# A change to a kernel

A Trainium2 kernel in raw Bass. Each change is traced through the code before it is run; then its result is given, and at the end why.

## The inputs

The reference program's inputs, by name, type and shape:

~~~text
x: float32 [8, 256, 512]
ctx_2048: float32 [8, 256, 512]
mask_BxS2_bk0: bool [8, 256]
L0_attn_q_weight: float32 [512, 512]
L0_attn_k_weight: float32 [512, 512]
L0_attn_v_weight: float32 [512, 512]
L0_attn_o_weight: float32 [512, 512]
L0_attn_q_bias: float32 [512]
L0_attn_k_bias: float32 [512]
L0_attn_v_bias: float32 [512]
L0_attn_o_bias: float32 [512]
L0_ffn_Wg: float32 [1408, 512]
L0_ffn_Wu: float32 [1408, 512]
L0_ffn_Wd: float32 [512, 1408]
L0_ffn_Wr: float32 [8, 512]
L0_ffn_Ag: float32 [8, 16, 512]
L0_ffn_Bg: float32 [8, 1408, 16]
L0_ffn_Au: float32 [8, 16, 512]
L0_ffn_Bu: float32 [8, 1408, 16]
L0_ffn_Ad: float32 [8, 16, 1408]
L0_ffn_Bd: float32 [8, 512, 16]
L1_attn_Wq: float32 [512, 512]
L1_attn_bq: float32 [512]
L1_attn_Wk: float32 [512, 512]
L1_attn_bk: float32 [512]
L1_attn_Wv: float32 [512, 512]
L1_attn_bv: float32 [512]
L1_attn_Wo: float32 [512, 512]
L1_attn_bo: float32 [512]
L1_xattn_ssm_kernel: float32 [32, 512]
L1_xattn_D: float32 [32]
L1_ffn_w1: float32 [2048, 512]
L1_ffn_b1: float32 [2048]
L1_ffn_ln_g: float32 [2048]
L1_ffn_ln_b: float32 [2048]
L1_ffn_w2: float32 [512, 2048]
L1_ffn_b2: float32 [512]
~~~

## The kernel

This version passes the check below. Parts that the changes do not touch are left out, as marked.

~~~python
from contextlib import ExitStack
import numpy as np
import concourse.bass as bass
from concourse import mybir
F32 = mybir.dt.float32
F32R = mybir.dt.float32r
BF16 = mybir.dt.bfloat16
ALU = mybir.AluOpType
ACT = mybir.ActivationFunctionType
AX = mybir.AxisListType
P = 128
B, T, D = 8, 256, 512
N = B * T
KT = D // P
CHUNK = 64
NC = N // CHUNK
# ... lines 17 to 19 left out
ROUND = 12582912.0
EPS = 1e-5
HEADS0, HD0 = 32, 16
GROUPS1, HD1 = 8, 64
DFF, FT = 1408, 11
E_, R_ = 8, 16
INNER, IT = 2048, 16
SH, SD = 32, 8
TB = T // P
class Chain:
    def __init__(self, engine, sem, i=None, per=0):
        self.engine, self.sem, self.i, self.per, self.n = engine, sem, i, per, 0
    def step(self, instruction):
        instruction.then_inc(self.sem, 1)
        self.n += 1
        self.engine.wait_ge(self.sem, self.n if self.i is None else self.i * self.per + self.n)
    def close(self):
        assert self.i is None or self.n == self.per, (self.n, self.per)
class Maker:
    def __init__(self, nc, ctx):
        self.nc, self.ctx = nc, ctx
    def sb(self, name, shape, dt=F32, side="left"):
        return self.ctx.enter_context(self.nc.sbuf_tensor(name, shape, dt, side=side))
    def ps(self, name, shape, dt=F32):
        return self.ctx.enter_context(self.nc.psum_tensor(name, shape, dt))
# ... lines 45 to 55 left out
        mk = Maker(nc, ctx)
# ... lines 57 to 74 left out
        peak = mk.sb("a0_peak", [NC, 1])
# ... lines 76 to 79 left out
        turned = [mk.ps(f"a0_tp{i}", [P, 512]) for i in range(2)]
# ... lines 81 to 86 left out
        s_ = {n: sem(f"a0_{n}") for n in names}
# ... lines 88 to 309 left out
def attention0_core(nc, io, sem, keep):
    HALF = HEADS0 // 2
    SLOTS = HALF // 2
    NS = 2 * B
    RING = 3
    STEPS = range(-4, NS + 2)
# ... lines 316 to 320 left out
    ring_at, turn_at = {}, {}
# ... lines 322 to 343 left out
        mk = Maker(nc, ctx)
# ... lines 345 to 364 left out
        v_turned, back_turned, turn_read = sem("a1_v_turned"), sem("a1_back_turned"), sem("a1_turn_read")
# ... lines 366 to 611 left out
    pool.tensor_tensor(stats[:, n, 9:10], stats[:, n, 8:9], keep["neghalf"][:, :], ALU.pow).then_inc(root_ready, 1)
def attention0_finish(nc, io, sem, keep):
    NT = N // P
    RING, RR = 4, 8
    SPAN = KT * NC
    held = ExitStack()
# ... lines 618 to 620 left out
        mk = Maker(nc, ctx)
        wide = mk.sb("a2_wide", [P, KT, D])
        beta = mk.sb("a2_beta", [P, KT])
        winv = mk.sb("a2_winv", [P, KT])
# ... lines 625 to 631 left out
        peak = mk.sb("a2_peak", [NC, 1])
# ... lines 633 to 648 left out
        stats = mk.sb("a2_stats", [P, NT, 10])
# ... lines 650 to 655 left out
        s_ = {n: sem(f"a2_{n}") for n in names}
# ... lines 657 to 697 left out
                            pool.tensor_tensor(stats[:, n, 9:10], stats[:, n, 8:9], keep["neghalf"][:, :], ALU.pow
                                               ).then_inc(s_["root_steps"], 1)
# ... lines 700 to 721 left out
                dve.tensor_scalar(pdiag[:, :], keep["ident"][0:NC, 0:NC], peak[:, :], None, ALU.mult).then_inc(s_["pdiag_ready"], 1)
# ... lines 723 to 746 left out
                ch.step(dve.tensor_tensor(tdiag[:, :], tinv[0:NC, :], keep["ident"][0:NC, 0:NC], ALU.mult))
# ... lines 748 to 852 left out
        mk = Maker(nc, ctx)
        keep["rows1"] = {}
        own = dict(keep, ws=mk.sb("ws", [P, 4 * KT]), unit=mk.sb("unit", [P, NC]),
                   cb=mk.sb("cb", [P, 3, KT, NC]), wt=mk.sb("wt", [P, 4, KT, D], BF16),
                   quant=mk.sb("quant", [P, KT, N], BF16), cf=mk.sb("cf", [P, KT, N]),
                   mx=mk.sb("mx", [P, KT, NC]), mn=mk.sb("mn", [P, KT, NC]),
                   factor=mk.sb("a1_factor", [P, 3, KT, NC]),
                   ks=[mk.sb(f"a1_ks{n}", [P, HEADS0 // 2, T], F32R) for n in range(2)],
# ... lines 861 to 866 left out
    mk = Maker(nc, ctx)
    keep = dict(ident=mk.sb("ident", [P, P]), identb=mk.sb("identb", [P, P], BF16),
                neghalf=mk.sb("neghalf", [P, 1]))
# ... lines 870 to 882 left out
def cross_attention(nc, io, sem, keep):
    NT = N // P
# ... lines 885 to 889 left out
    held = ExitStack()
    fix = Maker(nc, held)
    keep["experts"] = own = dict(
        held=held, wg=[fix.sb(f"f_wg{h}", [P, KT, DFF], F32R) for h in range(2)],
# ... lines 894 to 902 left out
    with keep["rows1"]["held"], ExitStack() as ctx:
        mk = Maker(nc, ctx)
# ... lines 905 to 917 left out
        stats = mk.sb("c_stats", [P, NT, 10])
# ... lines 919 to 928 left out
        s_ = {n: sem(f"c_{n}") for n in names}
# ... lines 930 to 943 left out
        with nc.Block() as block:
# ... lines 945 to 1034 left out
            def _(act):
                for s in range(NT + 6):
# ... lines 1037 to 1044 left out
                    if 0 <= n < NT:
# ... lines 1046 to 1048 left out
                        act.activation(prob[:, n % 2, :], score[:, n % 2, :], ACT.Exp, bias=negmax[:, n:n + 1],
                                       accum_out=rowsum[:, n:n + 1]).then_inc(s_["exp_done"], 1)
# ... lines 1051 to 1116 left out
def expert_feedforward(nc, io, sem, keep):
    ER = E_ * R_
    SCALING = 2.0
    NS = B * FT
# ... lines 1121 to 1126 left out
    for step in range(-1, B + 1):
# ... lines 1128 to 1134 left out
    own = keep["experts"]
    wg, wu, wa, ad, bd, wr = (own[n] for n in ("wg", "wu", "wa", "ad", "bd", "wr"))
    with own["held"], ExitStack() as ctx:
        mk = Maker(nc, ctx)
# ... lines 1139 to 1150 left out
        peak = mk.sb("f_peak", [P, TB])
# ... lines 1152 to 1157 left out
        stats = mk.sb("f_stats", [P, TB, 10])
# ... lines 1159 to 1170 left out
        s_ = {n: sem(f"f_{n}") for n in names}
# ... lines 1172 to 1175 left out
        def rows(name, b):
            return io[name][b * T:(b + 1) * T, :].rearrange("(n p) f -> p n f", p=P)
        with nc.Block() as block:
# ... lines 1179 to 1333 left out
            def _(act):
# ... lines 1335 to 1370 left out
                def silu(t, j):
                    n, i = t - j, INDEX[t, j]
                    act.wait_ge(gu_done[j], n + 1)
                    if i >= 2:
                        act.wait_ge(s_["hid_ready"], i - 1)
                    act.activation(gate[:, i % 2, :], gu[n % 3][:, 0, :], ACT.Silu).then_inc(s_["gate_ready"], 1)
# ... lines 1377 to 1593 left out
def attention1(nc, io, sem, keep):
    G = GROUPS1
    PR = G // 2
    RING = 4
    XT = 4
    STEPS = range(-2, B)
# ... lines 1600 to 1602 left out
    held = ExitStack()
    fix = Maker(nc, held)
    wmean, winv = fix.sb("g_wmean", [P, 2]), fix.sb("g_winv", [P, 2])
# ... lines 1606 to 1614 left out
    for step in STEPS:
# ... lines 1616 to 1618 left out
    with ExitStack() as ctx:
        mk = Maker(nc, ctx)
# ... lines 1621 to 1628 left out
        high = mk.sb("d_high", [P, 2, 2, KT, T], F32R)
# ... lines 1630 to 1641 left out
        stats = mk.sb("d_stats", [P, B, TB, 8])
# ... lines 1643 to 1653 left out
        s_ = {n: sem(f"d_{n}") for n in names}
# ... lines 1655 to 1660 left out
        with nc.Block() as block:
# ... lines 1662 to 1739 left out
                            pool.tensor_tensor(stats[:, b, q, 1:2], stats[:, b, q, 0:1], keep["neghalf"][:, :], ALU.pow
                                               ).then_inc(s_["root_ready"], 1)
            @block.tensor
            def _(pe):
# ... lines 1744 to 1777 left out
                def scores(b, pr):
# ... lines 1779 to 1781 left out
                    for q in range(TB):
                        cols = slice(q * P, (q + 1) * P)
                        for m, (qs, ks) in enumerate(((high, high), (high, low), (low, high))):
                            for e in range(2):
                                rows = slice(e * HD1, (e + 1) * HD1)
# ... lines 1787 to 1790 left out
                def turned_scores(b, pr):
# ... lines 1792 to 1796 left out
                    for t in range(TB):
                        cols = slice(t * P, (t + 1) * P)
                        for m, (ks, qs) in enumerate(((high, high), (low, high), (high, low))):
                            for e in range(2):
                                rows = slice(e * HD1, (e + 1) * HD1)
                                pe.matmul(st[:, e, t, :], ks[rows, b % 2, 1, pr, cols], qs[rows, b % 2, 0, pr, :],
                                          start=(m == 0), stop=False)
                        for e in range(2):
                            rows = slice(e * HD1, (e + 1) * HD1)
# ... lines 1806 to 1868 left out
            def _(act):
# ... lines 1870 to 1872 left out
                def high_part(b, wi, half):
                    n = ring_at["qk"[wi] + str(half), b]
                    act.wait_ge(s_["ring_done"], n + 1)
                    for f in range(2):
                        o = half * 2 + f
                        act.activation(high[:, b % 2, wi, o, :], ring[n % RING][:, f * T:(f + 1) * T], ACT.Identity,
                                       bias=beta[:, wi, o:o + 1]).then_inc(s_["high_done"], 1)
# ... lines 1880 to 1890 left out
                def scale_piece(c):
                    act.wait_ge(s_["winv_ready"], 2)
                    act.wait_ge(got_w[c % 2], 16 * (PIECES // 2 + c // 2 + 1))
                    act.activation(wraw[:, c % 2, :], wraw[:, c % 2, :], ACT.Identity, scale=winv[:, c // KT:c // KT + 1],
                                   bias=offset[:, 0:1]).then_inc(s_["w_scaled"], 1)
# ... lines 1896 to 1946 left out
            def _(dve):
# ... lines 1948 to 2006 left out
                dve.tensor_tensor(which[:, :], keep["ident"][:, 0:PR], keep["ident"][:, HD1:HD1 + PR], ALU.add
                                  ).then_inc(s_["made"], 1)
# ... lines 2009 to 2013 left out
                for step in STEPS:
# ... lines 2015 to 2064 left out
                    if nxt:
                        n = ring_at["max", step + 1]
                        dve.wait_ge(s_["ring_done"], n + 1)
                        dve.tensor_copy(nmaxT[:, :], ring[n % RING][:, 0:T]).then_inc(s_["ring_read"], 1)
# ... lines 2069 to 2072 left out
                normal(B - 1, 1)
# ... lines 2074 to 2079 stand in the diff
    WIDE = SD + SD // 2
# ... lines 2081 to 2084 left out
    RING = 4
# ... lines 2086 to 2091 stand in the diff
        cx = mk.sb("e_cx", [P, CR, KT, B, 2, WIDE])
# ... lines 2093 to 2095 left out
        kv = mk.sb("e_kv", [P, 2, KT, B, COLS])
# ... lines 2097 to 2108 stand in the diff
        got_x = [sem(f"e_got_x{u}") for u in range(4)]
        def every(h, first, diagonals, length):
            at = cx[:, h // 2 % CR, 0, :, h % 2, first:]
            return bass.AP(tensor=at.tensor, offset=at.offset, ap=[at.ap[0], [2 * WIDE, KT * B], [1, diagonals], [1, length]])
        def query(t, h, first, step, diagonals, length):
            at = qx[:, h // 2 % QR, t, :, h % 2, first:]
            return bass.AP(tensor=at.tensor, offset=at.offset, ap=[at.ap[0], [2 * WIDE, B], [step, diagonals], [1, length]])
        def own(u, t):
# ... lines 2117 to 2124 left out
        with nc.Block() as block:
            @block.sync
            def _(sp):
# ... lines 2128 to 2139 left out
                def tokens(n):
# ... lines 2141 to 2152 stand in the diff
                def sums(h):
# ... lines 2154 to 2161 left out
                def root(n):
# ... lines 2163 to 2166 left out
                    pool.tensor_tensor(stats[:, n, 4:5], stats[:, n, 3:4], keep["neghalf"][:, :], ALU.pow
                                       ).then_inc(s_["root_made"], 1)
                    pool.wait_ge(s_["root_made"], n + 1)
                    pool.tensor_tensor(stats[:, n, 5:6], stats[:, n, 1:2], stats[:, n, 4:5], ALU.mult
                                       ).then_inc(s_["root_ready"], 1)
                for n in range(NT):
# ... lines 2173 to 2178 stand in the diff
            @block.scalar
            def _(act):
# ... lines 2181 to 2204 left out
                def wraps(h):
                    act.wait_ge(s_["z_ready"], (h + 1) * KT)
                    for d in range(1, FAR + 1):
                        plane = planes[:, h % 2, :, HALF + d, :, :]
                        act.activation(plane[:, :, :, 0:d], plane[:, :, :, SD:SD + d], ACT.Copy).then_inc(s_["z_wrapped"], 1)
                def square(n):
                    act.wait_ge(s_["mean_ready"], n + 1)
                    act.activation(junk[:, n % 2, :], rows[:, n, :], ACT.Square, bias=stats[:, n, 1:2],
# ... lines 2213 to 2219 stand in the diff
                queries(0)
                for n in range(NT):
                    if n + 1 < NT:
                        widen(n + 1)
                        put(2 * n + 2)
                        queries(n + 1)
                    wraps(2 * n)
                    if n + 1 < NT:
                        put(2 * n + 3)
                    wraps(2 * n + 1)
                    if n >= 1:
# ... lines 2231 to 2236 stand in the diff
            @block.tensor
            def _(pe):
                def turn_x(n):
# ... lines 2240 to 2242 left out
                    for k in range(KT):
                        last = pe.transpose(px[:, k * P:(k + 1) * P], rows[:, n, k * P:(k + 1) * P], keep["ident"][:, :])
                    last.then_inc(s_["x_turned"], 1)
                def turn_z(n):
# ... lines 2247 to 2252 stand in the diff
                    last.then_inc(s_["z_turned"], 1)
# ... lines 2254 to 2266 left out
                for n in range(NT):
                    convolve(2 * n)
                    if n == 0:
# ... lines 2270 to 2278 stand in the diff
                def products(h):
# ... lines 2280 to 2290 left out
                def weigh(h):
# ... lines 2292 to 2296 left out
                    for t in range(KT):
# ... lines 2298 to 2304 left out
                        dve.tensor_tensor(moved(u, t), y[:, :, 1:1 + FAR, :], query(t, h, 0, 0, FAR, SD), ALU.mult
                                          ).then_inc(s_["z_ready"], 1)
                def add(n):
                    dve.wait_ge(s_["z_turned"], n + 1)
                    x = rows[:, n, :]
# ... lines 2310 to 2319 stand in the diff
                    if n >= 1:
                        add(n - 1)
                add(NT - 1)
# ... lines 2323 to 2334 stand in the diff
        return t if 0 <= t < NT else None
    def group_at(s, lead):
        t = s + lead
# ... lines 2338 to 2389 stand in the diff
        s_ = {n: sem(f"g_{n}") for n in names}
        stored = sem("g_stored")
        def tiles(g):
            return slice(g * GT, (g + 1) * GT)
# ... lines 2394 to 2408 stand in the diff
                sp.wait_ge(stored, 16 * NT)
            @block.gpsimd
            def _(pool):
                ch = Chain(pool, s_["ms_steps"])
                def root(row, n, length, done):
                    ch.step(pool.tensor_scalar(row[:, n + 1:n + 2], row[:, n:n + 1], 1.0 / length, EPS, ALU.mult, ALU.add))
                    pool.tensor_tensor(row[:, n + 2:n + 3], row[:, n + 1:n + 2], keep["neghalf"][:, :], ALU.pow).then_inc(done, 1)
# ... lines 2416 to 2432 stand in the diff
                        pool.wait_ge(s_["ssq2"], t + 1)
                        root(row2[:, t, :], 0, INNER, s_["root2"])
                    t = tile_at(s, 4)
                    if t is not None:
                        pool.wait_ge(s_["var1"], t + 1)
                        root(hs[:, t, :], 2, INNER, s_["hroot"])
                    t = tile_at(s, 7)
                    if t is not None:
                        pool.wait_ge(s_["var_ready"], t + 1)
                        root(stats[:, t, :], 7, 1.0, s_["root_ready"])
# ... lines 2443 to 2449 stand in the diff
                    act.activation(ha[:, t % 3, :], p1[:, :], ACT.Silu, scale=back1[:, t:t + 1]).then_inc(s_["silu_done"], 1)
# ... lines 2451 to 2469 stand in the diff
                        act.wait_ge(s_["shifted"], t + 1)
                        act.activation(junk[:, 1, :], hc[:, t % 4, :], ACT.Square, accum_out=row2[:, t, 0:1]).then_inc(s_["ssq2"], 1)
                    t = tile_at(s, 4)
                    if t is not None:
                        act.wait_ge(s_["mean_ready"], t + 1)
# ... lines 2475 to 2486 stand in the diff
                            act.wait_ge(s_["out_done"], t - 1)
                        for n in range(KT):
                            act.wait_ge(s_["q2_turned"], t * KT + n + 1)
                            act.activation(q2f[:, t % 2, n * 4:(n + 1) * 4, :], pq2[n % 2][:, :].rearrange("p (j t) -> p j t", t=P),
                                           ACT.Identity, bias=minus[:, :]).then_inc(s_["q2f_ready"], 1)
                    g = group_at(s, 1)
# ... lines 2493 to 2499 stand in the diff
                def claim(item):
                    n = turn_at[item]
                    if n >= 1:
                        pe.wait_ge(s_["turn_read"], n)
                def turn_second(t, first, last):
                    if first == 0:
                        pe.wait_ge(s_["q2_ready"], t + 1)
                    for n in range(first, last):
                        if t * KT + n >= 2:
                            pe.wait_ge(s_["q2f_ready"], t * KT + n - 1)
                        for i in range(4):
                            j = n * 4 + i
                            block = pe.transpose(pq2[n % 2][:, i * P:(i + 1) * P], hc[:, t % 4, j * P:(j + 1) * P],
                                                 keep["ident"][:, :])
# ... lines 2514 to 2521 stand in the diff
                        last.then_inc(s_["turned"], 1)
                    t = tile_at(s, 7)
                    if t is not None:
# ... lines 2525 to 2532 stand in the diff
                    t = tile_at(s, 6)
# ... lines 2534 to 2560 stand in the diff
                        last.then_inc(s_["turned"], 1)
            @block.vector
            def _(dve):
                xs, ys, tails = Chain(dve, s_["x_steps"]), Chain(dve, s_["y_steps"]), Chain(dve, s_["tail_steps"])
# ... lines 2565 to 2612 stand in the diff
                        dve.wait_ge(s_["gelu_done"], t + 1)
                        dve.tensor_scalar(hs[:, t, 1:2], hs[:, t, 0:1], -1.0 / INNER, None, ALU.mult).then_inc(s_["mean_ready"], 1)
                    t = tile_at(s, 8)
                    if t is not None:
                        x = xt[:, t, :]
                        dve.wait_ge(s_["root_ready"], t + 1)
                        dve.tensor_scalar(x, x, stats[:, t, 6:7], stats[:, t, 9:10], ALU.subtract, ALU.mult
# ... lines 2620 to 2635 stand in the diff
                                                 ).then_inc(s_["gained"], 1)
                    t = tile_at(s, 5)
                    if t is not None:
# ... lines 2639 to 2646 left out
                        dve.scalar_tensor_tensor(x, pout[:, :], row2[:, t, 6:7], x, ALU.mult, ALU.add).then_inc(s_["added"], 1)
# ... lines 2648 to 2651 left out
                    if t is not None:
# ... lines 2653 to 2656 left out
                        dve.tensor_scalar(y, y, row[:, 7:8], ROUND, ALU.mult, ALU.add).then_inc(s_["q2_ready"], 1)
# ... lines 2658 to 2667 stand in the diff
    cont = np.ascontiguousarray
    x = a["x"].reshape(N, D)
    ctx = a["ctx_2048"].reshape(N, D)
# ... lines 2671 to 2700 left out
def program(nc, io, stages=STAGES):
    with ExitStack() as ctx:
        keep = constants(nc, ctx)
# ... lines 2704 to 2715 left out
    arrays, io = {}, {}
    for name, a in layouts(inputs).items():
        arrays[f"in_{name}"] = a
        io[name] = nc.dram_tensor(f"in_{name}", a.shape, mybir.dt.from_np(a.dtype), kind="ExternalInput").ap()
    for name, (shape, dt) in SCRATCH.items():
        io[name] = nc.dram_tensor(name, shape, dt, kind="Internal").ap()
# ... lines 2722 to 2725 left out
~~~

## The check

Each version is built for the chip and then run in the instruction-level simulator with its race detector on. The run must end, and the outputs must be finite and agree with the reference within bounds. A version can fail by a data race, a semaphore race, a deadlock, NaN or inf, wrong values, a read of memory that it has not written, or a refusal by the build. The simulator fills memory that was never written with NaN and refuses most reads of bytes that still belong to an earlier tile. The race detector takes semaphore waits and drains, with what follows from them, as order. Queue order serves between TensorE's matmuls and transposes, except in the row-tile case below; on another engine it does not order a compute instruction's write after an earlier compute instruction's read, whatever the distance. It also counts as data races, when nothing orders them, two engines on one PSUM bank and 32-partition quadrant, reads included; two matmuls from different row tiles of one tiling mode into one bank and quadrant; and two Pool instructions in which different Q7 cores both read or both write the same 16 partitions, the cores being counted from each operand's start partition. A wait on an engine's compute instruction covers its earlier compute instructions. Most reads of SBUF or PSUM bytes last written under another tensor's name are refused, padding included.

## Change 1, to the kernel above

~~~diff
--- before.py
+++ after.py
@@ -2074,6 +2074,50 @@
 STAGES.append(attention1)
 def by_heads(ap, n):
     return ap.rearrange("(b h i) f -> h b i f", b=B, i=2 * SD)[n]
+GT = 4
+def ternary_early(nc, held):
+    fix, g = Maker(nc, held), {}
+    nt = N // P
+    g["w1"] = fix.sb("g_w1", [P, KT, INNER], BF16)
+    g["w2"] = fix.sb("g_w2", [P, IT, D], BF16)
+    g["bpart"] = fix.sb("g_bpart", [4, INNER], F32R)
+    g["gain"], g["shift"] = fix.sb("g_gain", [P, INNER]), fix.sb("g_shift", [P, INNER])
+    g["b2"] = fix.sb("g_b2", [P, D])
+    g["wfac"], g["takes"], g["minus"] = fix.sb("g_wfac", [P, 1]), fix.sb("g_takes", [4, 2]), fix.sb("g_minus", [P, 1])
+    g["xq"] = fix.sb("g_xq", [P, 2, D])
+    g["junk_x"] = fix.sb("g_junk_x", [P, GT, D], BF16)
+    g["q1f"] = fix.sb("g_q1f", [P, 2, KT, P], BF16)
+    for name in ("ssq", "peak", "meansq", "xroot", "top", "back1", "fore1", "inv1", "lift"):
+        g[name] = fix.sb(f"g_{name}", [P, nt])
+    g["lhigh"] = fix.sb("g_lhigh", [P, nt], F32R)
+    g["lcols"] = fix.sb("g_lcols", [P, nt, 4])
+    g["lrows"] = fix.sb("g_lrows", [4, 2, GT * P], F32R)
+    g["p1"] = fix.ps("g_p1", [P, INNER])
+    return g
+def group_scales(dve, xs, g, wmean, of, fore_ready, lift_ready):
+    xs.step(dve.tensor_tensor(g["top"][:, of], g["peak"][:, of], g["xroot"][:, of], ALU.mult))
+    xs.step(dve.tensor_scalar(g["top"][:, of], g["top"][:, of], 1e-5, None, ALU.max))
+    dve.tensor_scalar(g["back1"][:, of], g["top"][:, of], 1 / 127.0, wmean[:, 0:1], ALU.mult, ALU.mult).then_inc(xs.sem, 1)
+    xs.n += 1
+    xs.step(dve.reciprocal(g["inv1"][:, of], g["top"][:, of]))
+    dve.scalar_tensor_tensor(g["fore1"][:, of], g["inv1"][:, of], 127.0, g["xroot"][:, of], ALU.mult, ALU.mult).then_inc(fore_ready, 1)
+    xs.step(dve.tensor_scalar(g["lift"][:, of], g["inv1"][:, of], g["wfac"][:, :], None, ALU.mult))
+    xs.step(dve.tensor_copy(g["lhigh"][:, of], g["lift"][:, of]))
+    high = g["lhigh"][:, of].bitcast(F32)
+    dve.tensor_copy(g["lcols"][:, of, 0:2], high.unsqueeze(2).broadcast_to([P, GT, 2])).then_inc(xs.sem, 1)
+    xs.n += 1
+    xs.step(dve.tensor_tensor(g["lcols"][:, of, 2:4], g["lift"][:, of].unsqueeze(2).broadcast_to([P, GT, 2]),
+                              high.unsqueeze(2).broadcast_to([P, GT, 2]), ALU.subtract))
+    dve.sem_inc(lift_ready, 1)
+def ternary_products(pe, g, t):
+    for n in range(INNER // 512):
+        pe.matmul(g["p1"][:, n * 512:(n + 1) * 512], g["lrows"][:, t // GT % 2, t % GT * P:(t % GT + 1) * P],
+                  g["bpart"][:, n * 512:(n + 1) * 512], start=True, stop=False)
+    for n in range(INNER // 512):
+        for j in range(KT):
+            last = pe.matmul(g["p1"][:, n * 512:(n + 1) * 512], g["q1f"][:, t % 2, j, :], g["w1"][:, j, n * 512:(n + 1) * 512],
+                             start=False, stop=(j == KT - 1))
+    return last
 def long_convolution(nc, io, sem, keep):
     NT = N // P
     FAR = SD // 2 - 1
@@ -2086,6 +2130,9 @@
     CR, QR, ZR = 3, 3, 2
     own_rows = Maker(nc, keep["ternary"]["held"]).sb("x_rows", [P, NT, D])
     keep["ternary"]["rows"] = rows = own_rows
+    keep["ternary"]["early"] = g = ternary_early(nc, keep["ternary"]["held"])
+    wmean, winv = keep["ternary"]["wmean"], keep["ternary"]["winv"]
+    first = slice(0, GT)
     with ExitStack() as ctx:
         mk = Maker(nc, ctx)
         ctr = mk.sb("e_ctr", [P, 2, KT, B, 4 * SD])
@@ -2097,12 +2144,16 @@
         planes = mk.sb("e_planes", [P, 2, KT, SD, B, WIDE])
         junk = mk.sb("e_junk", [P, 2, D])
         stats = mk.sb("e_stats", [P, NT, 6])
-        py = [mk.ps(f"e_py{n}", [P, 512]) for n in range(RING)]
+        brow = mk.sb("g_brow", [4, INNER])
+        bhigh = mk.sb("g_bhigh", [4, INNER], F32R)
+        py = [g["p1"][:, n * 512:(n + 1) * 512] for n in range(RING)]
         pc = [mk.ps(f"e_pc{n}", [P, 512]) for n in range(2)]
         px = mk.ps("e_px", [P, 512])
         pz = mk.ps("e_pz", [P, 512])
         names = ("c_wide", "x_turned", "q_ready", "c_ready", "kv_ready", "y_done", "z_ready", "z_wrapped", "z_added", "add_steps", "z_turned",
-                 "added", "mean_ready", "square_ready", "root_steps", "root_made", "root_ready")
+                 "added", "mean_ready", "square_ready", "root_steps", "root_made", "root_ready", "x_ready",
+                 "b1_in", "t_loaded", "t_consts", "t_bhigh", "t_bpart", "t_ssq", "t_peak", "t_meansq", "t_root", "t_steps", "t_fore",
+                 "t_lift", "t_xq", "t_turned", "t_read", "t_h")
         s_ = {n: sem(f"e_{n}") for n in names}
         got_c = [sem(f"e_got_c{u}") for u in range(2)]
         got_t = [sem(f"e_got_t{u}") for u in range(CR)]
@@ -2141,12 +2192,29 @@
                     if n >= 4:
                         sp.wait_ge(s_["x_turned"], n - 3)
                     sp.dma_start(rows[:, n, :], by_heads(io["x4"], n)).then_inc(got_x[n % 4], 16)
+                def ternary_load(n):
+                    if n < KT:
+                        sp.dma_start(g["w1"][:, n, :], io["ternary"][n]).then_inc(s_["t_loaded"], 16)
+                    elif n == KT:
+                        sp.dma_start(g["gain"][:, :], io["lng"].broadcast_to([P, INNER])).then_inc(s_["t_loaded"], 16)
+                    elif n == KT + 1:
+                        sp.dma_start(g["shift"][:, :], io["lnb"].broadcast_to([P, INNER])).then_inc(s_["t_loaded"], 16)
+                    elif n < 2 * KT + 2:
+                        k = n - KT - 2
+                        sp.dma_start(g["w2"][:, k * 4:(k + 1) * 4, :], io["ternary"][KT + k].rearrange("p (j o) -> p j o", o=D)
+                                     ).then_inc(s_["t_loaded"], 16)
+                    else:
+                        sp.dma_start(g["b2"][:, :], io["b2"].broadcast_to([P, D])).then_inc(s_["t_loaded"], 16)
                 contexts(0)
+                sp.dma_start(brow[:, :], io["b1"].broadcast_to([4, INNER])).then_inc(s_["b1_in"], 16)
                 for n in range(NT):
                     taps(n)
                     tokens(n)
+                    if 4 <= n < 4 + 2 * KT + 3:
+                        ternary_load(n - 4)
                     if n % 2 == 1 and n + 1 < NT:
                         contexts(n // 2 + 1)
+                sp.wait_ge(s_["t_loaded"], 16 * (2 * KT + 3))
             @block.gpsimd
             def _(pool):
                 ch = Chain(pool, s_["add_steps"])
@@ -2173,6 +2241,13 @@
                     sums(2 * n)
                     if n >= 2:
                         root(n - 2)
+                    if n == 8:
+                        pool.wait_ge(s_["t_ssq"], GT)
+                        pool.tensor_scalar(g["meansq"][:, first], g["ssq"][:, first], 1.0 / D, EPS, ALU.mult, ALU.add
+                                           ).then_inc(s_["t_meansq"], 1)
+                        pool.wait_ge(s_["t_meansq"], 1)
+                        pool.tensor_tensor(g["xroot"][:, first], g["meansq"][:, first], keep["neghalf"][:, :].broadcast_to([P, GT]),
+                                           ALU.pow).then_inc(s_["t_root"], 1)
                     sums(2 * n + 1)
                 root(NT - 2)
                 root(NT - 1)
@@ -2213,7 +2288,10 @@
                                    accum_out=stats[:, n, 2:3]).then_inc(s_["square_ready"], 1)
                 def normal(n):
                     act.wait_ge(s_["root_ready"], n + 1)
-                    act.activation(rows[:, n, :], rows[:, n, :], ACT.Identity, bias=stats[:, n, 5:6], scale=stats[:, n, 4:5])
+                    act.activation(rows[:, n, :], rows[:, n, :], ACT.Identity, bias=stats[:, n, 5:6], scale=stats[:, n, 4:5]
+                                   ).then_inc(s_["x_ready"], 1)
+                act.wait_ge(s_["b1_in"], 16)
+                act.activation(bhigh[:, :], brow[:, :], ACT.Copy).then_inc(s_["t_bhigh"], 1)
                 widen(0)
                 put(0)
                 put(1)
@@ -2231,6 +2309,19 @@
                         square(n - 1)
                     if n >= 2:
                         normal(n - 2)
+                    if n == 6:
+                        act.wait_ge(s_["x_ready"], GT)
+                        for q in range(GT):
+                            act.activation(g["junk_x"][:, q, :], rows[:, q, :], ACT.Square, accum_out=g["ssq"][:, q:q + 1]
+                                           ).then_inc(s_["t_ssq"], 1)
+                    if n == 10:
+                        act.wait_ge(s_["t_turned"], 1)
+                        act.activation(g["lrows"][:, 0, :], pz[0:4, :], ACT.Copy).then_inc(s_["t_read"], 1)
+                    if n == 11:
+                        act.wait_ge(s_["t_turned"], 2)
+                        act.wait_ge(s_["t_consts"], 4)
+                        act.activation(g["q1f"][:, 0, :, :], pz[:, :].rearrange("p (k t) -> p k t", k=KT), ACT.Identity,
+                                       bias=g["minus"][:, :]).then_inc(s_["t_read"], 1)
                 normal(NT - 2)
                 square(NT - 1)
                 normal(NT - 1)
@@ -2247,6 +2338,8 @@
                     pe.wait_ge(s_["z_added"], 2 * n + 2)
                     if n >= 1:
                         pe.wait_ge(s_["added"], n)
+                    if n in (9, 10):
+                        pe.wait_ge(s_["t_read"], n - 8)
                     for k in range(KT):
                         last = pe.transpose(pz[:, k * P:(k + 1) * P], zf[:, n % ZR, k, :, :, :].rearrange("p b h i -> p (b h i)"),
                                             keep["ident"][:, :])
@@ -2270,9 +2363,25 @@
                         turn_x(0)
                     if n + 1 < NT:
                         turn_x(n + 1)
+                    if n == 10:
+                        pe.wait_ge(s_["t_lift"], 1)
+                        pe.wait_ge(s_["added"], n - 1)
+                        for q in range(GT):
+                            last = pe.transpose(pz[0:4, q * P:(q + 1) * P], g["lcols"][:, q, :], keep["ident"][:, :])
+                        last.then_inc(s_["t_turned"], 1)
+                    if n == 11:
+                        pe.wait_ge(s_["t_xq"], 1)
+                        pe.wait_ge(s_["added"], n - 1)
+                        for k in range(KT):
+                            last = pe.transpose(pz[:, k * P:(k + 1) * P], g["xq"][:, 0, k * P:(k + 1) * P], keep["ident"][:, :])
+                        last.then_inc(s_["t_turned"], 1)
                     convolve(2 * n + 1)
                     if n >= 1:
                         turn_z(n - 1)
+                pe.wait_ge(s_["z_ready"], SH * KT)
+                pe.wait_ge(s_["t_loaded"], 16 * (2 * KT + 3))
+                pe.wait_ge(s_["t_bpart"], 1)
+                ternary_products(pe, g, 0).then_inc(s_["t_h"], 1)
                 turn_z(NT - 1)
             @block.vector
             def _(dve):
@@ -2310,10 +2419,31 @@
                     dve.tensor_tensor_reduce(x, pz[:, :], x, 1.0, 0.0, ALU.add, ALU.add, stats[:, n, 0:1]).then_inc(s_["added"], 1)
                     dve.wait_ge(s_["added"], n + 1)
                     dve.tensor_scalar(stats[:, n, 1:2], stats[:, n, 0:1], -1.0 / D, None, ALU.mult).then_inc(s_["mean_ready"], 1)
+                dve.memset(g["minus"][:, :], -ROUND).then_inc(s_["t_consts"], 1)
+                dve.tensor_scalar(g["wfac"][:, :], winv[:, 0:1], 127.0, None, ALU.mult).then_inc(s_["t_consts"], 1)
+                dve.tensor_tensor(g["takes"][:, 0:1], keep["ident"][0:4, 1:2], keep["ident"][0:4, 3:4], ALU.add).then_inc(s_["t_consts"], 1)
+                dve.wait_ge(s_["t_consts"], 3)
+                dve.tensor_scalar(g["takes"][:, 1:2], g["takes"][:, 0:1], -1.0, None, ALU.mult).then_inc(s_["t_consts"], 1)
+                dve.wait_ge(s_["t_consts"], 4)
+                dve.wait_ge(s_["t_bhigh"], 1)
+                dve.scalar_tensor_tensor(g["bpart"][:, :], bhigh[:, :].bitcast(F32), g["takes"][:, 1:2], brow[:, :],
+                                         ALU.mult, ALU.add).then_inc(s_["t_bpart"], 1)
                 products(0)
                 for n in range(NT):
                     products(2 * n + 1)
                     weigh(2 * n)
+                    if 4 <= n < 4 + GT:
+                        dve.wait_ge(s_["x_ready"], n - 3)
+                        dve.tensor_reduce(g["peak"][:, n - 4:n - 3], rows[:, n - 4, :], AX.X, ALU.max, apply_absolute_value=True
+                                          ).then_inc(s_["t_peak"], 1)
+                    if n == 9:
+                        dve.wait_ge(s_["t_root"], 1)
+                        dve.wait_ge(s_["t_peak"], GT)
+                        group_scales(dve, Chain(dve, s_["t_steps"]), g, wmean, first, s_["t_fore"], s_["t_lift"])
+                    if n == 10:
+                        dve.wait_ge(s_["t_fore"], 1)
+                        dve.tensor_scalar(g["xq"][:, 0, :], rows[:, 0, :], g["fore1"][:, 0:1], ROUND, ALU.mult, ALU.add
+                                          ).then_inc(s_["t_xq"], 1)
                     if n + 1 < NT:
                         products(2 * n + 2)
                     weigh(2 * n + 1)
@@ -2323,12 +2453,15 @@
 STAGES.append(long_convolution)
 def ternary_feedforward(nc, io, sem, keep):
     NT = N // P
-    GT = 4
     NG = NT // GT
     QB = INNER // 512
     LAST = 9
-    STEPS = range(-3, NT + LAST)
+    STEPS = range(NT + LAST)
     own = keep["ternary"]
+    early = own["early"]
+    w2, gain, shift, b2, xq, junk_x, q1f, ssq, peak, meansq, xroot, back1, fore1, lcols, lrows, minus, p1 = (early[n] for n in (
+        "w2", "gain", "shift", "b2", "xq", "junk_x", "q1f", "ssq", "peak", "meansq", "xroot", "back1", "fore1", "lcols", "lrows",
+        "minus", "p1"))
     wmean, winv = own["wmean"], own["winv"]
     def tile_at(s, lag):
         t = s - lag
@@ -2338,52 +2471,24 @@
         return t // GT if 0 <= t < NT and t % GT == 0 else None
     turn_at = {}
     for s in STEPS:
-        if tile_at(s, 0) is not None:
+        if tile_at(s, 0):
             turn_at["q", tile_at(s, 0)] = len(turn_at)
         if group_at(s, 1) is not None:
             turn_at["f", group_at(s, 1)] = len(turn_at)
     with own["held"], ExitStack() as ctx:
         mk = Maker(nc, ctx)
-        w1 = mk.sb("g_w1", [P, KT, INNER], BF16)
-        w2 = mk.sb("g_w2", [P, IT, D], BF16)
-        wfac = mk.sb("g_wfac", [P, 1])
-        brow = mk.sb("g_brow", [4, INNER])
-        bhigh = mk.sb("g_bhigh", [4, INNER], F32R)
-        bpart = mk.sb("g_bpart", [4, INNER], F32R)
-        takes = mk.sb("g_takes", [4, 2])
-        gain = mk.sb("g_gain", [P, INNER])
-        shift = mk.sb("g_shift", [P, INNER])
-        b2 = mk.sb("g_b2", [P, D])
         xt = own["rows"]
-        xq = mk.sb("g_xq", [P, 2, D])
         junk = mk.sb("g_junk", [P, 2, INNER], BF16)
-        junk_x = mk.sb("g_junk_x", [P, GT, D], BF16)
-        ssq = mk.sb("g_ssq", [P, NT])
-        peak = mk.sb("g_peak", [P, NT])
-        meansq = mk.sb("g_meansq", [P, NT])
-        xroot = mk.sb("g_xroot", [P, NT])
-        top = mk.sb("g_top", [P, NT])
-        back1 = mk.sb("g_back1", [P, NT])
-        fore1 = mk.sb("g_fore1", [P, NT])
-        inv1 = mk.sb("g_inv1", [P, NT])
-        lift = mk.sb("g_lift", [P, NT])
-        lhigh = mk.sb("g_lhigh", [P, NT], F32R)
-        lcols = mk.sb("g_lcols", [P, NT, 4])
-        lrows = mk.sb("g_lrows", [4, 2, GT * P], F32R)
-        minus = mk.sb("g_minus", [P, 1])
-        q1f = mk.sb("g_q1f", [P, 2, KT, P], BF16)
         ha = mk.sb("g_ha", [P, 3, INNER])
         hc = mk.sb("g_hc", [P, 4, INNER])
         hs = mk.sb("g_hs", [P, NT, 5])
         row2 = mk.sb("g_row2", [P, NT, 8])
         q2f = mk.sb("g_q2f", [P, 2, IT, P], BF16)
         stats = mk.sb("g_stats", [P, NT, 10])
-        p1 = mk.ps("g_p1", [P, INNER])
         pq2 = [mk.ps(f"g_pq2{n}", [P, 512]) for n in range(2)]
         pq1 = mk.ps("g_pq1", [P, 512])
         pout = mk.ps("g_pout", [P, 512])
-        names = ("b1_in", "gain_in", "shift_in", "b2_in", "consts", "got_w1", "got_w2", "bhigh_ready", "bpart_ready",
-                 "ssq1", "max1", "ms_steps", "root1", "x_steps", "fore_ready", "lift_ready", "turned", "turn_read", "q1_ready",
+        names = ("ssq1", "max1", "ms_steps", "root1", "x_steps", "fore_ready", "lift_ready", "turned", "turn_read", "q1_ready",
                  "h_done", "silu_done", "gelu_done", "mean_ready", "var1", "hroot", "gained", "shifted", "max2", "ssq2", "root2",
                  "y_steps", "q2_ready", "q2_turned", "q2f_ready", "out_done", "b2_added", "tail_steps", "added", "var_ready",
                  "root_ready", "x_ready")
@@ -2394,15 +2499,6 @@
         with nc.Block() as block:
             @block.sync
             def _(sp):
-                sp.dma_start(brow[:, :], io["b1"].broadcast_to([4, INNER])).then_inc(s_["b1_in"], 16)
-                for k in range(KT):
-                    sp.dma_start(w1[:, k, :], io["ternary"][k]).then_inc(s_["got_w1"], 16)
-                sp.dma_start(gain[:, :], io["lng"].broadcast_to([P, INNER])).then_inc(s_["gain_in"], 16)
-                sp.dma_start(shift[:, :], io["lnb"].broadcast_to([P, INNER])).then_inc(s_["shift_in"], 16)
-                for k in range(KT):
-                    sp.dma_start(w2[:, k * 4:(k + 1) * 4, :], io["ternary"][KT + k].rearrange("p (j o) -> p j o", o=D)
-                                 ).then_inc(s_["got_w2"], 16)
-                sp.dma_start(b2[:, :], io["b2"].broadcast_to([P, D])).then_inc(s_["b2_in"], 16)
                 for t in range(NT):
                     sp.wait_ge(s_["x_ready"], t + 1)
                     sp.dma_start(by_heads(io["x6"], t), xt[:, t, :]).then_inc(stored, 16)
@@ -2416,17 +2512,16 @@
                 for s in STEPS:
                     g = group_at(s, 3)
                     if g is not None:
-                        pool.wait_ge(s_["ssq1"], (g + 1) * GT)
+                        pool.wait_ge(s_["ssq1"], g * GT)
                         ch.step(pool.tensor_scalar(meansq[:, tiles(g)], ssq[:, tiles(g)], 1.0 / D, EPS, ALU.mult, ALU.add))
                         pool.tensor_tensor(xroot[:, tiles(g)], meansq[:, tiles(g)], keep["neghalf"][:, :].broadcast_to([P, GT]), ALU.pow
                                            ).then_inc(s_["root1"], 1)
                     t = tile_at(s, 1)
                     if t is not None:
-                        pool.wait_ge(s_["q1_ready"], t + 1)
+                        if t >= 1:
+                            pool.wait_ge(s_["q1_ready"], t)
                         if t >= 4:
                             pool.wait_ge(s_["shifted"], t - 3)
-                        if t == 0:
-                            pool.wait_ge(s_["b2_in"], 16)
                         pool.tensor_tensor(xt[:, t, :], xt[:, t, :], b2[:, :], ALU.add).then_inc(s_["b2_added"], 1)
                     t = tile_at(s, 5)
                     if t is not None:
@@ -2443,7 +2538,8 @@
             @block.scalar
             def _(act):
                 def silu(t):
-                    act.wait_ge(s_["h_done"], t + 1)
+                    if t >= 1:
+                        act.wait_ge(s_["h_done"], t)
                     if t >= 3:
                         act.wait_ge(s_["gained"], t - 2)
                         act.wait_ge(s_["var1"], t - 2)
@@ -2451,19 +2547,24 @@
                 def gelu(t):
                     act.wait_ge(s_["silu_done"], t + 1)
                     act.activation(ha[:, t % 3, :], ha[:, t % 3, :], ACT.Gelu, accum_out=hs[:, t, 0:1]).then_inc(s_["gelu_done"], 1)
-                act.wait_ge(s_["consts"], 4)
+                def quantised(t):
+                    act.wait_ge(s_["turned"], turn_at["q", t] + 1)
+                    if t >= 3:
+                        act.wait_ge(s_["h_done"], t - 2)
+                    act.activation(q1f[:, t % 2, :, :], pq1[:, :].rearrange("p (k t) -> p k t", k=KT), ACT.Identity,
+                                   bias=minus[:, :]).then_inc(s_["turn_read"], 1)
+                silu(0)
+                quantised(1)
+                gelu(0)
                 for s in STEPS:
                     g = group_at(s, 3)
                     if g is not None:
                         for t in range(g * GT, (g + 1) * GT):
                             act.activation(junk_x[:, t % GT, :], xt[:, t, :], ACT.Square, accum_out=ssq[:, t:t + 1]
                                            ).then_inc(s_["ssq1"], 1)
-                        if g == 0:
-                            act.wait_ge(s_["b1_in"], 16)
-                            act.activation(bhigh[:, :], brow[:, :], ACT.Copy).then_inc(s_["bhigh_ready"], 1)
                     for lag in (2, 3) if s % 2 == 0 else (3, 2):
                         t = tile_at(s, lag)
-                        if t is not None:
+                        if t:
                             silu(t) if lag == 2 else gelu(t)
                     t = tile_at(s, 5)
                     if t is not None:
@@ -2475,12 +2576,8 @@
                         act.activation(junk[:, 0, :], ha[:, t % 3, :], ACT.Square, bias=hs[:, t, 1:2],
                                        accum_out=hs[:, t, 2:3]).then_inc(s_["var1"], 1)
                     t = tile_at(s, 0)
-                    if t is not None:
-                        act.wait_ge(s_["turned"], turn_at["q", t] + 1)
-                        if t >= 2:
-                            act.wait_ge(s_["h_done"], t - 1)
-                        act.activation(q1f[:, t % 2, :, :], pq1[:, :].rearrange("p (k t) -> p k t", k=KT), ACT.Identity,
-                                       bias=minus[:, :]).then_inc(s_["turn_read"], 1)
+                    if t is not None and t >= 2:
+                        quantised(t)
                     t = tile_at(s, 6)
                     if t is not None:
                         if t >= 2:
@@ -2493,7 +2590,7 @@
                     if g is not None:
                         act.wait_ge(s_["turned"], turn_at["f", g] + 1)
                         if g >= 2:
-                            act.wait_ge(s_["h_done"], (g - 1) * GT)
+                            act.wait_ge(s_["h_done"], (g - 1) * GT - 1)
                         act.activation(lrows[:, g % 2, :], pq1[0:4, :], ACT.Copy).then_inc(s_["turn_read"], 1)
             @block.tensor
             def _(pe):
@@ -2514,8 +2611,8 @@
                         block.then_inc(s_["q2_turned"], 1)
                 for s in STEPS:
                     t = tile_at(s, 0)
-                    if t is not None:
-                        pe.wait_ge(s_["q1_ready"], t + 1)
+                    if t:
+                        pe.wait_ge(s_["q1_ready"], t)
                         claim(("q", t))
                         for j in range(KT):
                             last = pe.transpose(pq1[:, j * P:(j + 1) * P], xq[:, t % 2, j * P:(j + 1) * P], keep["ident"][:, :])
@@ -2525,8 +2622,6 @@
                         pe.wait_ge(s_["q2f_ready"], (t + 1) * KT)
                         if t >= 1:
                             pe.wait_ge(s_["added"], t)
-                        else:
-                            pe.wait_ge(s_["got_w2"], 16 * KT)
                         for j in range(IT):
                             last = pe.matmul(pout[:, :], q2f[:, t % 2, j, :], w2[:, j, :], start=(j == 0), stop=(j == IT - 1))
                         last.then_inc(s_["out_done"], 1)
@@ -2534,27 +2629,16 @@
                     if t is not None:
                         turn_second(t, 0, 2)
                     t = tile_at(s, 1)
-                    if t is not None:
-                        if t >= 1:
-                            pe.wait_ge(s_["silu_done"], t)
-                        else:
-                            pe.wait_ge(s_["got_w1"], 16 * KT)
-                            pe.wait_ge(s_["bpart_ready"], 1)
+                    if t:
+                        pe.wait_ge(s_["silu_done"], t)
                         pe.wait_ge(s_["turn_read"], turn_at["q", t] + 1)
-                        for n in range(QB):
-                            pe.matmul(p1[:, n * 512:(n + 1) * 512], lrows[:, t // GT % 2, t % GT * P:(t % GT + 1) * P],
-                                      bpart[:, n * 512:(n + 1) * 512], start=True, stop=False)
-                        for n in range(QB):
-                            for j in range(KT):
-                                last = pe.matmul(p1[:, n * 512:(n + 1) * 512], q1f[:, t % 2, j, :], w1[:, j, n * 512:(n + 1) * 512],
-                                                 start=False, stop=(j == KT - 1))
-                        last.then_inc(s_["h_done"], 1)
+                        ternary_products(pe, early, t).then_inc(s_["h_done"], 1)
                     t = tile_at(s, 6)
                     if t is not None:
                         turn_second(t, 2, KT)
                     g = group_at(s, 1)
                     if g is not None:
-                        pe.wait_ge(s_["lift_ready"], g + 1)
+                        pe.wait_ge(s_["lift_ready"], g)
                         claim(("f", g))
                         for i in range(GT):
                             last = pe.transpose(pq1[0:4, i * P:(i + 1) * P], lcols[:, g * GT + i, :], keep["ident"][:, :])
@@ -2565,48 +2649,23 @@
                 def group_peaks(g):
                     dve.tensor_reduce(peak[:, tiles(g)], xt[:, tiles(g), :], AX.X, ALU.max, apply_absolute_value=True
                                       ).then_inc(s_["max1"], 1)
-                def group_scales(g):
-                    of = tiles(g)
-                    dve.wait_ge(s_["root1"], g + 1)
-                    dve.wait_ge(s_["max1"], g + 1)
-                    xs.step(dve.tensor_tensor(top[:, of], peak[:, of], xroot[:, of], ALU.mult))
-                    xs.step(dve.tensor_scalar(top[:, of], top[:, of], 1e-5, None, ALU.max))
-                    dve.tensor_scalar(back1[:, of], top[:, of], 1 / 127.0, wmean[:, 0:1], ALU.mult, ALU.mult).then_inc(s_["x_steps"], 1)
-                    xs.n += 1
-                    xs.step(dve.reciprocal(inv1[:, of], top[:, of]))
-                    dve.scalar_tensor_tensor(fore1[:, of], inv1[:, of], 127.0, xroot[:, of], ALU.mult, ALU.mult
-                                             ).then_inc(s_["fore_ready"], 1)
-                    xs.step(dve.tensor_scalar(lift[:, of], inv1[:, of], wfac[:, :], None, ALU.mult))
-                    xs.step(dve.tensor_copy(lhigh[:, of], lift[:, of]))
-                    high = lhigh[:, of].bitcast(F32)
-                    dve.tensor_copy(lcols[:, of, 0:2], high.unsqueeze(2).broadcast_to([P, GT, 2])).then_inc(s_["x_steps"], 1)
-                    xs.n += 1
-                    xs.step(dve.tensor_tensor(lcols[:, of, 2:4], lift[:, of].unsqueeze(2).broadcast_to([P, GT, 2]),
-                                              high.unsqueeze(2).broadcast_to([P, GT, 2]), ALU.subtract))
-                    dve.sem_inc(s_["lift_ready"], 1)
                 def scales(row):
                     ys.step(dve.tensor_scalar(row[:, 4:5], row[:, 3:4], row[:, 2:3], 1e-5, ALU.mult, ALU.max))
                     dve.tensor_scalar(row[:, 6:7], row[:, 4:5], 1 / 127.0, wmean[:, 1:2], ALU.mult, ALU.mult).then_inc(s_["y_steps"], 1)
                     ys.n += 1
                     ys.step(dve.reciprocal(row[:, 5:6], row[:, 4:5]))
                     ys.step(dve.tensor_scalar(row[:, 7:8], row[:, 5:6], row[:, 2:3], 127.0, ALU.mult, ALU.mult))
-                dve.memset(minus[:, :], -ROUND).then_inc(s_["consts"], 1)
-                dve.tensor_scalar(wfac[:, :], winv[:, 0:1], 127.0, None, ALU.mult).then_inc(s_["consts"], 1)
-                dve.tensor_tensor(takes[:, 0:1], keep["ident"][0:4, 1:2], keep["ident"][0:4, 3:4], ALU.add).then_inc(s_["consts"], 1)
-                dve.wait_ge(s_["consts"], 3)
-                dve.tensor_scalar(takes[:, 1:2], takes[:, 0:1], -1.0, None, ALU.mult).then_inc(s_["consts"], 1)
-                dve.wait_ge(s_["consts"], 4)
                 for s in STEPS:
                     g = group_at(s, 2)
                     if g is not None:
-                        group_scales(g)
+                        dve.wait_ge(s_["root1"], g)
+                        dve.wait_ge(s_["max1"], g)
+                        group_scales(dve, xs, early, wmean, tiles(g), s_["fore_ready"], s_["lift_ready"])
                     t = tile_at(s, 5)
                     if t is not None:
                         y = hc[:, t % 4, :]
                         dve.wait_ge(s_["hroot"], t + 1)
                         dve.wait_ge(s_["gained"], t + 1)
-                        if t == 0:
-                            dve.wait_ge(s_["shift_in"], 16)
                         dve.scalar_tensor_tensor(y, y, hs[:, t, 4:5], shift[:, :], ALU.mult, ALU.add).then_inc(s_["shifted"], 1)
                     t = tile_at(s, 4)
                     if t is not None:
@@ -2620,16 +2679,15 @@
                                           ).then_inc(s_["x_ready"], 1)
                     t = tile_at(s, -1)
                     if t is not None:
-                        dve.wait_ge(s_["fore_ready"], t // GT + 1)
-                        if t >= 2:
+                        if t >= GT:
+                            dve.wait_ge(s_["fore_ready"], t // GT)
+                        if t >= 3:
                             dve.wait_ge(s_["turned"], turn_at["q", t - 2] + 1)
                         dve.tensor_scalar(xq[:, t % 2, :], xt[:, t, :], fore1[:, t:t + 1], ROUND, ALU.mult, ALU.add
                                           ).then_inc(s_["q1_ready"], 1)
                     t = tile_at(s, 4)
                     if t is not None:
                         dve.wait_ge(s_["mean_ready"], t + 1)
-                        if t == 0:
-                            dve.wait_ge(s_["gain_in"], 16)
                         if t >= 4:
                             dve.wait_ge(s_["q2_turned"], (t - 3) * KT)
                         dve.scalar_tensor_tensor(hc[:, t % 4, :], ha[:, t % 3, :], hs[:, t, 1:2], gain[:, :], ALU.add, ALU.mult
@@ -2658,10 +2716,6 @@
                     g = group_at(s, 3)
                     if g is not None:
                         group_peaks(g)
-                        if g == 0:
-                            dve.wait_ge(s_["bhigh_ready"], 1)
-                            dve.scalar_tensor_tensor(bpart[:, :], bhigh[:, :].bitcast(F32), takes[:, 1:2], brow[:, :],
-                                                     ALU.mult, ALU.add).then_inc(s_["bpart_ready"], 1)
 STAGES.append(ternary_feedforward)
 def layouts(inputs):
     a = {k: np.asarray(v) for k, v in inputs.items()}
~~~

### Trace

1. Diff in order.
 - `ternary_early`: moves the ternary stage's weights, scales, `xq`, `q1f`, `lrows` and PSUM `g_p1` (4 banks) into the `held` stack. `group_scales` and `ternary_products` become shared functions.
 - `long_convolution` allocation: `brow`, `bhigh`; `py` becomes four 512-column slices of `p1`; new semaphores `x_ready`, `b1_in`, `t_*`.
 - SP: `ternary_load`, one load per trip, on `t_loaded`.
 - Pool: at n == 8, `meansq` and `xroot` of tiles 0..3.
 - ACT: `x_ready` on `normal`, `bhigh`, squares at n == 6, reads of `pz` at n == 10 and n == 11 on `t_read`.
 - PE: `turn_z` gains a wait on `t_read` for n in (9, 10); extra transposes into `pz` at n == 10 and n == 11; `ternary_products(pe, g, 0)` after the loop.
 - DVE: constants, `bpart`, peaks at n 4..7, `group_scales` at n == 9, `xq` at n == 10.
 - `ternary_feedforward`: `STEPS` starts at 0; tile 0 and group 0 drop out of the early steps, and their counts fall by one tile or one group.

2. PSUM space. Convolution stage: `p1` 8 KiB per partition is 4 banks, `pc` 2, `px` 1, `pz` 1, which is 8 of 8. Ternary stage: `p1` 4, `pq2` 2, `pq1` 1, `pout` 1, again 8. Each `py` slice is 512 fp32 = 2 KiB, exactly one bank. This closes. SBUF: early tensors come to about 73 KiB, `brow` and `bhigh` add 16 KiB, `rows` is 32 KiB and `planes` 24 KiB. Three allocations and `COLS` are left out, so no total can be formed.

3. `t_loaded`. SP calls `ternary_load(n - 4)` for n = 4..14, eleven loads: 4 of w1, gain, shift, 4 of w2, b2. The wait is 16 * (2*4 + 3) = 176, the full sum, so partial DMA increments cannot satisfy it. As the Trainium skill's DMA page states, only the full count means that the data landed. PE and SP both wait for 176. Closed.

4. Constants and bias. `bhigh` waits `b1_in` 16 on ACT; DVE waits `t_bhigh` 1, which follows that ACT wait, and reads both `brow` and `bhigh`. `t_consts` runs 1, 2, 3, wait 3, 4, wait 4. `takes` and `wfac` are thus written before use. Closed.

5. Statistics of group 0. ACT at n == 6 has passed `normal(4)`, so `x_ready` can reach 5 and the wait for 4 is met. Pool at n == 8 waits `t_ssq` 4, then steps `t_meansq` and gives `t_root`. DVE at n == 4..7 waits `x_ready` 1..4, and row n - 4 was normalised in ACT trip n - 2. DVE at n == 9 waits `t_root` 1 and `t_peak` 4. In `group_scales` the chain counts 1, 2, 3 (bare), 4, 5, 6, 7 (bare), 8, each wait matching its total; the last covers the earlier `lcols` write before `sem_inc`. Closed.

6. Shared bank `pz`: is the transposed `lcols` block protected from the previous `add`? PE at n == 10 waits `t_lift` 1 and `added` 9. `turn_z(8)`, issued at PE trip 9, was read by `add(8)`, which makes `added` 9. The bank is free. The transposes raise `t_turned` to 1, and ACT copies `pz[0:4, :]` with `.then_inc(s_["t_read"], 1)`. `turn_z(9)`, called by `turn_z(n - 1)` in trip 10, must then hold until that copy: `if n in (9, 10): pe.wait_ge(s_["t_read"], n - 8)`, that is, `t_read` >= 1. As a guard on the bytes this is sound.

7. Can ACT reach that copy while PE stands at `turn_z(9)`? ACT's trip 10 in queue order: `widen(11)`, `put(22)`, `queries(11)`, `wraps(20)`, `put(23)`, `wraps(21)`, `square(9)`, `normal(8)`, and only then the `if n == 10:` block. `wraps(21)` needs `z_ready` 88 from `weigh(21)`, fed by `convolve(21)`, which PE issues ahead of `turn_z(9)`. That part has no visible link back to `turn_z(9)`.

8. `square(9)` opens with `act.wait_ge(s_["mean_ready"], n + 1)`, the value 10. The shown increment of `mean_ready` is in `add`, once per n, so 10 is given by `add(9)`, run in DVE trip 10 by `if n >= 1: add(n - 1)`. `add(9)` opens with `dve.wait_ge(s_["z_turned"], n + 1)`, again 10. The increment of `z_turned` is the last line of `turn_z`, once per call, so 10 comes from `turn_z(9)`.

9. Closing the ring: `turn_z(9)` on PE waits `t_read` 1; `t_read` is raised only by ACT in its n == 10 and n == 11 blocks; the n == 10 block stands after `square(9)` in the ACT stream; `square(9)` waits `mean_ready` 10; that needs `add(9)`; that needs `turn_z(9)`. Each wait blocks its engine's own stream. Is the index off by one somewhere that would break it? Trip 9 for comparison: `square(8)` waits `mean_ready` 9, `add(8)` waits `z_turned` 9, and `turn_z(8)` has no `t_read` wait because 8 is not in (9, 10). Trip 9 passes. The tail `normal(NT - 2)`, `square(NT - 1)` confirms that the loop's last square is NT - 2 at trip NT - 1, so `square(n - 1)` at trip n is right. The ring stands whatever the timing.

10. The second pair has the same shape: `turn_z(10)` waits `t_read` 2, from ACT's n == 11 block after `square(10)`, which needs `mean_ready` 11 from `add(10)`, which needs `turn_z(10)`. It would be met later.

11. Remaining places, briefly. `ternary_products(pe, g, 0)` waits `z_ready` 128, by which DVE has ended its `weigh` reads of `py`; `t_read` 2 would have been seen by PE at `turn_z(10)`. `q1f[0]` and `lrows[0]` are written under those increments. In the next stage, `turn_at` omits tile 0, `q1_ready` and `h_done` count from tile 1, and `quantised(1)` waits `turned` 1, fed by `xq` of tile 1 at DVE step 0. Nothing shown there fails sooner than trip 10 of the convolution stage.

12. Weighing. No certain race or unwritten read was met in the shown lines before trip 10. The build's space total is open. The ring of step 9 involves ACT, DVE and PE and holds on every schedule, so the forecast is that the run stops in `long_convolution` at n = 10, with ACT at `mean_ready` 10, DVE held from `z_turned` 10, and PE at `t_read` 1.

Verdict before the run: it deadlocks (chance of passing: 3 in 100).

### Result

The version deadlocked.

~~~text
DeadlockException: Deadlock detected!
simulate(): machine quiescent with 22 timeline(s) still parked — deadlock:
  core 0 I-21139: parked on SemWait { wait: SyncWait { sync_type: semaphore, id: 106, ant_name: Some("e_y_done"), wait_mode: sem_ge_imm, wait_value: Some(96), wait_reg: None }, receive_overhead_ns: 0 }
  core 0 I-21350: parked on SemWait { wait: SyncWait { sync_type: semaphore, id: 108, ant_name: Some("e_z_wrapped"), wait_mode: sem_ge_imm, wait_value: Some(69), wait_reg: None }, receive_overhead_ns: 35 }
  core 0 I-21742: parked on SemWait { wait: SyncWait { sync_type: semaphore, id: 113, ant_name: Some("e_mean_ready"), wait_mode: sem_ge_imm, wait_value: Some(10), wait_reg: None }, receive_overhead_ns: 8 }
  core 0 I-22342: parked on SemWait { wait: SyncWait { sync_type: semaphore, id: 133, ant_name: Some("e_t_read"), wait_mode: sem_ge_imm, wait_value: Some(1), wait_reg: None }, receive_overhead_ns: 29 }
[cut]
~~~

## Trying a fix

Step 9 found this fault: ACT is parked on `e_mean_ready` 10 and PE on `e_t_read` 1; the message is cut before any `e_z_turned` line. ACT's `pz` copy must precede `square(9)`. Step 10's pair, `t_read` 2 behind `square(10)`, needs the same move.

~~~diff
--- before.py
+++ after.py
@@ -2306,4 +2306,12 @@
                         put(2 * n + 3)
                     wraps(2 * n + 1)
+                    if n == 10:
+                        act.wait_ge(s_["t_turned"], 1)
+                        act.activation(g["lrows"][:, 0, :], pz[0:4, :], ACT.Copy).then_inc(s_["t_read"], 1)
+                    if n == 11:
+                        act.wait_ge(s_["t_turned"], 2)
+                        act.wait_ge(s_["t_consts"], 4)
+                        act.activation(g["q1f"][:, 0, :, :], pz[:, :].rearrange("p (k t) -> p k t", k=KT), ACT.Identity,
+                                       bias=g["minus"][:, :]).then_inc(s_["t_read"], 1)
                     if n >= 1:
                         square(n - 1)
@@ -2315,12 +2323,4 @@
                             act.activation(g["junk_x"][:, q, :], rows[:, q, :], ACT.Square, accum_out=g["ssq"][:, q:q + 1]
                                            ).then_inc(s_["t_ssq"], 1)
-                    if n == 10:
-                        act.wait_ge(s_["t_turned"], 1)
-                        act.activation(g["lrows"][:, 0, :], pz[0:4, :], ACT.Copy).then_inc(s_["t_read"], 1)
-                    if n == 11:
-                        act.wait_ge(s_["t_turned"], 2)
-                        act.wait_ge(s_["t_consts"], 4)
-                        act.activation(g["q1f"][:, 0, :, :], pz[:, :].rearrange("p (k t) -> p k t", k=KT), ACT.Identity,
-                                       bias=g["minus"][:, :]).then_inc(s_["t_read"], 1)
                 normal(NT - 2)
                 square(NT - 1)
~~~

PE issues the extra transposes before `convolve(2 * n + 1)`, so `t_turned` 1 and 2 need no later `turn_z`; they need `added` 9 and 10 from earlier DVE trips. ACT then raises `t_read` before it waits for `mean_ready`, and both rings open. No count or allocation changes. The remaining risk is a race or wrong value in the ternary handover that the deadlock hid; its shown counts for tile 1 onward agree. Chance of passing: 85 in 100.

The patched version passed the check.

The run confirms that both rings open and that the rest of the version then passes; the patched version was not run on a chip. The patch cures the fault and drops no wait. `square(9)` and `square(10)` now stand behind the `pz` reads. Right after `wraps(2 * n)` looks like another place, but that rests partly on left-out lines. The two block moves were tested only together, so the need for the second is not proven by the run.

## Why change 1 failed

A wait is met only if what raises its semaphore does not stand, in its own engine's stream, behind a wait that needs the waiting engine to go on. Before the change `turn_z` waited for `z_added` and `added` only, and in the printed lines ACT did not read `pz`.

The ring comes from the code on every schedule, so a chip would hang too (not run); the Trainium skill's page on debugging hangs names unsatisfiable semaphore waits as a cause.

The trace in hindsight. The forecast was right, and for the true cause. Steps 7 to 9 decided it and hold. Recounted: 11 loads and 176, chain total 8, `z_ready` 88 and 128, PSUM 8 banks.

Step 2 left the SBUF total open because of left-out lines; the version built and ran, so it fitted. Step 11's claim about the end of the `weigh` reads rests partly on left-out lines; the patched version keeps those lines and gives no failure. Step 10's second ring was never reached in the failing run, and the patched version moves that block as well.

To carry over. When an extra use of a shared buffer, such as a PSUM bank, is slotted into a pipeline and the buffer's next writer must wait for its reader, list every wait that stands before that reader in its own engine's stream. Check that none depends on that next writer or on anything that stands behind the writer's wait in its engine's stream.
